# A change to a kernel

A Trainium2 kernel in raw Bass. Each change is traced through the code before it is run; then its result is given, and at the end why.

## The inputs

From the reference program:

~~~python
kernel_name = 'mk_conv_seq_d4_conv_nhwc768_r2_ee526c'
~~~

The reference program's inputs, by name, type and shape:

~~~text
x: float32 [2, 64, 64, 384]
L0_conv_w1: float32 [2, 8, 48, 48]
L0_conv_b1: float32 [2, 8, 48]
L0_conv_w2: float32 [2, 8, 48, 48]
L0_conv_b2: float32 [2, 8, 48]
L1_conv_ln1_g: float32 [384]
L1_conv_ln1_b: float32 [384]
L1_conv_ln2_g: float32 [384]
L1_conv_ln2_b: float32 [384]
L1_conv_w1: float32 [2, 8, 48, 48]
L1_conv_b1: float32 [2, 8, 48]
L1_conv_w2: float32 [2, 8, 48, 48]
L1_conv_b2: float32 [2, 8, 48]
L1_conv_mlp_w1: float32 [384, 1536]
L1_conv_mlp_b1: float32 [1536]
L1_conv_mlp_w2: float32 [1536, 384]
L1_conv_mlp_b2: float32 [384]
L2_conv_w1r: float32 [48, 48]
L2_conv_w1i: float32 [48, 48]
L2_conv_b1: float32 [48, 2]
L2_conv_w2r: float32 [48, 48]
L2_conv_w2i: float32 [48, 48]
L2_conv_b2: float32 [48, 2]
L3_conv_w1: float32 [8, 48, 48, 2]
L3_conv_b1: float32 [8, 48, 2]
L3_conv_w2: float32 [8, 48, 48, 2]
L3_conv_b2: float32 [8, 48, 2]
~~~

## The kernel

This version passes the check below. Parts that the changes do not touch are left out, as marked.

~~~python
from contextlib import ExitStack
import concourse.bass as bass
from concourse import mybir
ALU = mybir.AluOpType
ACT = mybir.ActivationFunctionType
F32 = mybir.dt.float32
F32R = mybir.dt.float32r
P = 128
BATCH, SIDE, CHANNELS = 2, 64, 384
BLOCKS, BLOCK = 8, 48
PAIR = 2 * BLOCK
PAIRS = CHANNELS // PAIR
HALF = SIDE // 2
HIDDEN = 4 * CHANNELS
KC, HC = CHANNELS // P, HIDDEN // P
TOKENS = 4 * P
TILES = BATCH * SIDE * SIDE // TOKENS
LAG = 2
WPART = 2 * CHANNELS
WPARTS = KC * HIDDEN // WPART
LAMBDA = 0.01
ONE_ROW = SIDE + BLOCK
ONE_GELU = 8.0
LN_EPS = 1e-5
LAYERS = 4
SPAN = BATCH * HALF
CHAN = 8
CHUNKS = BLOCK // CHAN
TWINS = CHUNKS // 2
PIECES = ((0, 0), (0, 1), (1, 1), (1, 0))
ROWCHUNK = 8
ROWCHUNKS = SIDE // ROWCHUNK
PARTS = 4
PART_ROWS = SIDE // PARTS
COLS = 8
RING = CHUNKS
AHEAD = 3
STATS = PAIRS + 1
SIGNS = 5
# ... lines 40 to 42 left out
ROWS = ONE_ROW + 1
MIX = SIDE + BLOCK
SECOND, BIAS = ROWS, ROWS + PAIR
W_COLS = BIAS + 1
MINUS = ROWS
READY_SECOND = MINUS + BLOCK
READY_BIAS = READY_SECOND + PAIR
W_ALL = READY_BIAS + 1
W_STEPS = 6
class Layer:
    def __init__(self, index, kh, forward, inverse, act, shrink, norm):
        self.index, self.kh, self.forward, self.inverse = index, kh, forward, inverse
        self.act, self.shrink, self.norm = act, shrink, norm
        self.full = kh == SIDE
        self.spread = 2 * BATCH if self.full else BATCH
        self.first_rows = 1 if self.full else 0
        sizes = [6, 8, 8, 8, 8, 8, 8, 6, 6] if self.full else [16] * 4
        starts = [sum(sizes[:n]) for n in range(len(sizes))]
        self.groups = list(zip(starts, sizes))
        self.n = len(sizes)
# ... lines 63 to 65 left out
    def column(self, slot):
        if slot >= SPAN:
            return slot - SPAN, C_D2B
        return slot, C_D2A if slot < BATCH else C_D2
LAYER = [Layer(0, SIDE, 1.0, 1.0 / SIDE, ACT.Relu, True, False),
         Layer(1, HALF, 1.0 / SIDE, 1.0, ACT.Gelu, False, True),
         Layer(2, SIDE, 1.0 / SIDE, 1.0, ACT.Relu, True, False),
         Layer(3, SIDE, 1.0 / SIDE, 1.0, ACT.Relu, True, False)]
SEGMENTS = [(0, BLOCKS), (BLOCKS, 2 * BLOCKS), (2 * BLOCKS, 4 * BLOCKS)]
UNITS = LAYERS * PAIRS
def layer_of(g):
    return LAYER[g // BLOCKS]
def groups_before(g):
    return sum(LAYER[n // BLOCKS].n for n in range(g))
def spread_before(g):
    return sum(LAYER[n // BLOCKS].n * LAYER[n // BLOCKS].spread for n in range(g))
def shrunk_before(g):
    return sum(LAYER[n // BLOCKS].n for n in range(g) if LAYER[n // BLOCKS].shrink)
def buffer_of(unit):
    return unit % 3 if unit < 2 * PAIRS else (unit - 2 * PAIRS) % 3
def uses_before(unit):
    return sum(buffer_of(n) == buffer_of(unit) for n in range(unit))
def rows_at(g, t):
    if not layer_of(g).full:
        return [(g - 2, 2 * t), (g - 2, 2 * t + 1)]
    if t == layer_of(g).n - 1:
        return [(g - 1, 0)]
    return [(g - 2, t + 1)] if t < ROWCHUNKS - 1 else []
def leads(g):
    return any(g == first for first, _ in SEGMENTS)
def z_before(g, k=0):
    return sum(TWINS * (2 if leads(n) else 4) for n in range(g)) + k * (2 if leads(g) else 4)
def z_shared_before(g, k=0):
    return sum(2 * TWINS for n in range(g) if leads(n)) + (2 * k if leads(g) else 0)
def at_slot(order, t):
    return [k for k, slot in enumerate(order) if slot == t]
def iterate(engine, count, body):
    body(0, False)
    with engine.Fori(1, count - 1) as i:
        body(i, False)
    body(count - 1, True)
def first_of(i):
    return isinstance(i, int) and i == 0
def wait_past(engine, semaphore, value):
    if not isinstance(value, int) or value > 0:
        engine.wait_ge(semaphore, value)
def build(nc, x, consts, spectral, lncols, ln1, cols, w1, w2, b2, out):
    with ExitStack() as ctx:
        def sb(name, shape):
            return ctx.enter_context(nc.sbuf_tensor(name, shape, F32))
        def sbr(name, shape):
            return ctx.enter_context(nc.sbuf_tensor(name, shape, F32R))
        def sem(name):
            return ctx.enter_context(nc.semaphore(name))
        after = [nc.dram_tensor(f"after_{n}", (BATCH, SIDE * SIDE, CHANNELS), F32).ap() for n in range(4)]
# ... lines 121 to 137 left out
        with ExitStack() as scope:
            def sb(name, shape, dtype=F32):
                return scope.enter_context(nc.sbuf_tensor(name, shape, dtype))
            xs.extend([sb("xs1", [P, SIDE, PAIR]), sb("xs2", [P, SIDE, PAIR])])
            with nc.sbuf_tensor("wraw", [P, WPART], F32) as wraw:
# ... lines 143 to 149 left out
            clamp = sb("clamp", [P, COLS * BLOCK])
# ... lines 151 to 153 left out
        with ExitStack() as scope:
            def sb(name, shape, dtype=F32):
                return scope.enter_context(nc.sbuf_tensor(name, shape, dtype))
# ... lines 157 to 159 left out
            with nc.sbuf_tensor("w1raw", [P, KC * HIDDEN], F32) as w1raw:
# ... lines 161 to 163 left out
            g = sb("g", [P, 2, TOKENS])
            sb("rest", [P, SIDE * PAIR - KC * HIDDEN - CHANNELS - 2 * TOKENS])
            xm = sb("xm", [P, 2, 4, CHANNELS])
            mt = sb("mt", [P, KC, TOKENS])
            sb("rest2", [P, SIDE * STATS * 6 + RING * CHAN * SIDE - 2 * 4 * CHANNELS - KC * TOKENS])
            with nc.sbuf_tensor("w2raw", [P, KC * HIDDEN], F32) as w2raw:
                pass
            w2l = sb("w2l", [P, KC * HIDDEN], F32R)
            w2h = sb("w2h", [P, KC * HIDDEN], F32R)
            gl = sb("gl", [P, 4, TOKENS], F32R)
            xh = sb("xh", [P, 2, 4, CHANNELS])
            mth[0] = sb("mth0", [P, KC, TOKENS], F32R)
            mtl[0] = sb("mtl0", [P, KC, TOKENS], F32R)
            gh = sb("gh", [P, 4, TOKENS], F32R)
        ps = ctx.enter_context(nc.psum_tensor("ps", [P, 8, 512], F32))
        F1_BANKS, F6_BANKS = (0, 1), (6, 7)
        F2_BANK, M1_BANK, M2_BANK, F5_BANK = 2, 3, 4, 5
        LAST_BANKS = (F5_BANK, M1_BANK)
        LEAD_BANKS = (F1_BANKS, F6_BANKS, F1_BANKS)
        TURN_BANKS, MM1_BANKS, MM2_BANKS = (6, 7), (4, 5), (0, 1, 2, 3)
        s_first, s_second, s_const, s_wts = sem("s_first"), sem("s_second"), sem("s_const"), sem("s_wts")
        x_loaded = [sem(f"x_loaded{n}") for n in range(3)]
        stored = [sem(f"stored{n}") for n in range(3)]
        x_first = sem("x_first")
        w_loaded, w_ready = [sem("w_loaded0"), sem("w_loaded1")], sem("w_ready")
        f1_done, f2_done, m1_done, m2_done = sem("f1_done"), sem("f2_done"), sem("m1_done"), sem("m2_done")
        f5_done, f6_done = sem("f5_done"), sem("f6_done")
        z_ready, zf_ready, h_ready = sem("z_ready"), sem("zf_ready"), sem("h_ready")
        clamped, u_ready, v_ready = sem("clamped"), sem("u_ready"), sem("v_ready")
        res_ready, gap_clear, u_clear = sem("res_ready"), sem("gap_clear"), sem("u_clear")
        u_imag, z_shared = sem("u_imag"), sem("z_shared")
        centred, xn_ready, rows_ready, sum_ready = sem("centred"), sem("xn_ready"), sem("rows_ready"), sem("sum_ready")
        gained, zf_part, u_part, col_ready = sem("gained"), sem("zf_part"), sem("u_part"), sem("col_ready")
# ... lines 197 to 209 left out
        def basis(col, width=P):
            return const[:, col:col + width]
        ident = basis(C_ID)
        LOADS = 16 * BATCH * PARTS
        TURN_AT = 8
        def image(a, b, first, rows, unit):
            i = unit % PAIRS
            return a[b].rearrange("(h w) c -> w h c", w=SIDE)[:, first:first + rows, i * PAIR:(i + 1) * PAIR]
        def residual(g, first, rows):
            n = g % 2
            return xs[buffer_of(g // 2)][:, first:first + rows, n * BLOCK:(n + 1) * BLOCK]
        def spectrum_piece(g, k, j, a, banks):
            first = 2 * k * CHAN + j
            to = z[a * SIDE:(a + 1) * SIDE, g % 2, :, first:first + 2 * CHAN - 1:2]
            data = ps[j * SIDE:(j + 1) * SIDE, banks[0]:banks[1] + 1, :]
            return (to.rearrange("p (k b) c -> p k b c", b=BATCH),
                    data.rearrange("p b (c a k) -> p a k b c", a=2, k=HALF)[:, a])
        def channels(g, k):
            first = g % 2 * BLOCK + k * CHAN
            return xs[buffer_of(g // 2)][:, :, first:first + CHAN].rearrange("p h c -> p c h")
        def tile_view(a, b, n):
            return a[b].rearrange("(n j w) c -> w n j c", w=SIDE, j=4)[:, bass.ds(n, 1)].rearrange("w o j c -> w (o j) c")
        block = ctx.enter_context(nc.Block())
        @block.sync
        def _(sp):
            def load_weights(unit):
                layer, i = unit // PAIRS, unit % PAIRS
                if unit >= 2:
                    sp.wait_ge(w_ready, W_STEPS * (unit - 1))
                sp.dma_start(wstage[:, unit % 2, :, :],
                             spectral[layer].rearrange("(g k) p n -> p g k n", k=2)[:, i]
                             ).then_inc(w_loaded[unit % 2], 16)
            def load_rows(unit, b, part, rows=PART_ROWS):
                first = part * PART_ROWS
                sp.dma_start(xs[buffer_of(unit)][b * SIDE:(b + 1) * SIDE, first:first + rows, :],
                             image(layer_in[unit // PAIRS], b, first, rows, unit)
                             ).then_inc(x_loaded[buffer_of(unit)], 16)
            def load_tile(r, n):
                for b in range(BATCH):
                    sp.dma_start(xm[b * SIDE:(b + 1) * SIDE, r], tile_view(after[1], b, n)).then_inc(m_loaded[r], 16)
            def load_unit(unit):
                for part in range(PARTS):
                    for b in range(BATCH):
                        load_rows(unit, b, part)
            def store_unit(unit):
                for part in range(PARTS):
                    sp.wait_ge(res_ready, ROWCHUNKS * (2 * unit + 1) + PART_ROWS // ROWCHUNK * (part + 1))
                    for b in range(BATCH):
                        sp.dma_start(image(layer_out[unit // PAIRS], b, part * PART_ROWS, PART_ROWS, unit),
# ... lines 259 to 264 left out
            def wait_stored(unit):
                sp.wait_ge(stored[buffer_of(unit)], LOADS * (uses_before(unit) + 1))
            def split_loads():
                for m in range(WPARTS):
                    if m:
                        sp.wait_ge(wpart_high, m)
                    sp.dma_start(wraw[:, :], w1[m // 2 * P:(m // 2 + 1) * P, m % 2 * WPART:(m % 2 + 1) * WPART]
                                 ).then_inc(wpart_loaded, 16)
            def units(first, last):
                load_weights(first + 2)
                for unit in range(first, last):
                    if unit == 2 * PAIRS - 1:
                        for n in range(PAIRS, 2 * PAIRS - 1):
                            wait_stored(n)
                        for b in range(BATCH):
                            sp.dma_start(xm[b * SIDE:(b + 1) * SIDE, 0, :, 0:CHANNELS - PAIR],
                                         tile_view(after[1], b, 0)[:, :, 0:CHANNELS - PAIR]).then_inc(m_loaded[0], 16)
                        sp.wait_ge(f2_done, groups_before(2 * BLOCKS))
                        sp.dma_start(w2raw[:, :].rearrange("p (k n) -> p k n", k=HC),
                                     w2.rearrange("(k p) n -> p k n", p=P)).then_inc(w2_loaded, 16)
# ... lines 285 to 342 left out
        def _(pe):
            def f1(g, k):
                L = layer_of(g)
                chunk = CHUNKS * g + 2 * k + 1
                if L.norm and g == BLOCKS:
                    pe.wait_ge(rows_ready, SIDE)
                elif L.norm:
                    pe.wait_ge(xn_ready, chunk - CHUNKS * (BLOCKS + 1) + 1)
                else:
                    pe.wait_ge(xt_ready, chunk + 1 - (CHUNKS * BLOCKS if L.index > 1 else 0))
                free = z_before(g, k - 1 if leads(g) and k == TWINS - 1 else k)
                shared = z_shared_before(g, k - 1 if k == TWINS - 1 else 0)
                if free:
                    pe.wait_ge(z_ready, free)
                if shared:
                    pe.wait_ge(z_shared, shared)
                banks = LEAD_BANKS[k] if leads(g) else F1_BANKS
                if leads(g) and g and k == 1:
                    pe.wait_ge(res_ready, ROWCHUNKS * g)
                for c in range(CHAN):
                    slot, first = (chunk - 1 + c // (CHAN // 2)) % RING, c % (CHAN // 2) * 2
                    for b in range(BATCH):
                        rows = slice(b * SIDE, (b + 1) * SIDE)
                        for j in range(2):
                            mm = pe.matmul(ps[j * SIDE:(j + 1) * SIDE, banks[b], c * SPAN:(c + 1) * SPAN],
                                           xn[rows, slot, first + j, :], const[rows, C_D1:C_D1 + SPAN],
                                           start=True, stop=True)
                mm.then_inc(f1_done, 1)
            def f2(g, t):
                L = layer_of(g)
                if t == 0:
                    pe.wait_ge(z_ready, z_before(g + 1))
                    if leads(g):
                        pe.wait_ge(z_shared, z_shared_before(g + 1))
                    if g == 0:
                        pe.wait_ge(s_second, 16)
                        pe.wait_ge(gap_clear, 1)
                start, size = L.groups[t]
                for n in range(size):
                    slot, col = L.column(start + n)
                    for a in range(2):
                        mm = pe.matmul(ps[a * SIDE:a * SIDE + BLOCK, F2_BANK, n * L.kh:(n + 1) * L.kh],
                                       z[:, g % 2, slot, :], basis(col + a * SIDE, L.kh), start=True, stop=True)
                mm.then_inc(f2_done, 1)
            def m1(g, t):
                L = layer_of(g)
                unit = g // 2
                if t == 0 and g % 2 == 0:
                    pe.wait_ge(w_ready, W_STEPS * (unit + 1))
                n = groups_before(g) + t
                pe.wait_ge(zf_ready, n + 1)
                width = L.groups[t][1] * L.kh
                for rows in (slice(0, SIDE), slice(SIDE, ROWS)):
                    mm = pe.matmul(ps[rows, M1_BANK, 0:width], w[unit % 2][0:MIX, g % 2, rows],
                                   zf[0:MIX, n % 2, 0:width], start=True, stop=True)
                mm.then_inc(m1_done, 1)
            def m2(g, t):
                L = layer_of(g)
                n = groups_before(g) + t
                pe.wait_ge(h_ready, n + 1)
                if n >= 1:
                    pe.wait_ge(u_ready, spread_before(g) + L.spread * t)
                mix = w[g // 2 % 2]
                start, size = L.groups[t]
                if L.full:
                    for c in range(size):
                        p, b = c // BATCH, c % BATCH
                        col = READY_SECOND if start + c < SPAN else MINUS
                        mm = pe.matmul(ps[b * SIDE:(b + 1) * SIDE, M2_BANK, p * PAIR:(p + 1) * PAIR],
                                       h[0:ROWS, n % 2, c * SIDE:(c + 1) * SIDE],
                                       mix[0:ROWS, g % 2, col:col + PAIR], start=True, stop=True)
                    mm.then_inc(m2_done, 1)
                    return
                before = (g - BLOCKS) * L.n + t
                if before:
                    pe.wait_ge(u_imag, BATCH * before)
                for q in range(size // BATCH):
                    for a in range(2):
                        col = READY_SECOND + a * BLOCK
                        mm = pe.matmul(ps[a * SIDE:(a + 1) * SIDE, M2_BANK, q * BLOCK:(q + 1) * BLOCK],
                                       h[0:ROWS, n % 2, q * SIDE:(q + 1) * SIDE],
                                       mix[0:ROWS, g % 2, col:col + BLOCK], start=True, stop=True)
                mm.then_inc(m2_done, 1)
            def f5(g, k, bank=F5_BANK, reuse=1):
                L = layer_of(g)
                n = CHUNKS * g + k
                if k == 0:
                    if g == 0:
                        pe.wait_ge(s_const, 16)
                    pe.wait_ge(u_ready, spread_before(g + 1))
                    if L.norm:
                        pe.wait_ge(u_imag, BATCH * L.n * (g - BLOCKS + 1))
                    if L.norm and g % BLOCKS < 2:
                        pe.wait_ge(u_clear, 2)
                if n >= reuse:
                    pe.wait_ge(v_ready, n + 1 - reuse)
                for c in range(CHAN):
                    for a in range(2):
                        mm = pe.matmul(ps[a * SIDE:(a + 1) * SIDE, bank, c * SIDE:(c + 1) * SIDE],
                                       u[:, g % 2, k * CHAN + c, BATCH * a:BATCH * a + SPAN],
                                       basis((C_D5 if L.full else C_D5H) + a * SIDE, SIDE),
                                       start=True, stop=True)
                mm.then_inc(f5_done, 1)
            def f6(g, k):
                n = ROWCHUNKS * g + k
                if k == 0:
                    pe.wait_ge(v_ready, CHUNKS * (g + 1))
                if n >= 2:
                    pe.wait_ge(res_ready, n - 1)
                rows = slice(k * ROWCHUNK, (k + 1) * ROWCHUNK)
                for a in range(2):
                    mm = pe.matmul(ps[a * SIDE:(a + 1) * SIDE, F6_BANKS[n % 2], 0:ROWCHUNK * BLOCK],
                                   basis(C_D6 + a * SIDE, SIDE), v[:, g % 2, rows, :].rearrange("p h c -> p (h c)"),
                                   start=True, stop=True)
                mm.then_inc(f6_done, 1)
            def spectral(first, last):
                for k in range(TWINS):
                    f1(first, k)
                for g in range(first, last):
                    L = layer_of(g)
                    for t in range(L.n):
                        if t:
                            m1(g, t - 1)
                        elif g > first:
                            m1(g - 1, layer_of(g - 1).n - 1)
                        rows = [r for r in rows_at(g, t) if r[0] >= first]
                        ahead = at_slot(L.f1_at, t) if g + 1 < last else []
                        behind = at_slot(L.f5_at, t) if g > first else []
                        for r in rows[0:1]:
                            f6(*r)
                        f2(g, t)
                        for k in ahead[0:1]:
                            f1(g + 1, k)
                        for k in behind[0:1]:
                            f5(g - 1, k)
                        for r in rows[1:]:
                            f6(*r)
                        for k in ahead[1:]:
                            f1(g + 1, k)
                        for k in behind[1:]:
                            f5(g - 1, k)
                        if t:
                            m2(g, t - 1)
                        elif g > first:
                            m2(g - 1, layer_of(g - 1).n - 1)
                g = last - 1
                m1(g, layer_of(g).n - 1)
                for k in range(L.first_rows, 4):
                    f6(g - 1, k)
                m2(g, layer_of(g).n - 1)
                f6(g - 1, 4)
                for k in range(CHUNKS):
                    if k < 3:
                        f6(g - 1, 5 + k)
                    f5(g, k, LAST_BANKS[k % 2], 2)
                for k in range(ROWCHUNKS):
                    f6(g, k)
            def turn(r, i, k):
                if k == 0:
                    pe.wait_ge(xh_ready, 4 * (r + 1) + i * 8)
                if k >= 2:
                    pe.wait_ge(mt_ready, KC * r + k - 1 + i * (2 * KC))
                for j in range(4):
                    mm = pe.transpose(ps[:, TURN_BANKS[k % 2], j * P:(j + 1) * P],
                                      xh[:, r, j, k * P:(k + 1) * P], ident)
                mm.then_inc(turned, 1)
            def token_mlp():
                def first(r, i, n):
# ... lines 511 to 516 left out
                    for k in range(KC):
                        at = slice(k * HIDDEN + n * P, k * HIDDEN + (n + 1) * P)
                        for m, (a, b) in enumerate([(w1h, mth), (w1h, mtl), (w1l, mth)]):
                            mm = pe.matmul(ps[:, MM1_BANKS[n % 2], :], a[:, at], b[r][:, k, :],
                                           start=k == 0 and m == 0, stop=k == KC - 1 and m == 2)
                    mm.then_inc(mm1_done, 1)
                def second(r, i, n):
                    pe.wait_ge(g_low, HC * r + n + 1 + i * (2 * HC))
# ... lines 525 to 529 left out
                    for j in range(4):
# ... lines 531 to 534 left out
                        if n == HC - 1:
                            mm.then_inc(mm2_done, 1)
                def tile(r, i, following):
                    for t in range(HC + LAG):
                        if t < HC:
                            first(r, i, t)
                        if 0 <= t - TURN_AT < KC and following:
                            turn(*following, t - TURN_AT)
                        if t >= LAG:
                            second(r, i, t - LAG)
                def body(i, last):
                    tile(0, i, (1, i))
                    tile(1, i, None if last else (0, i + 1))
# ... lines 548 to 557 left out
        def _(act):
            def f1(g, k, pieces):
                act.wait_ge(f1_done, TWINS * g + k + 1)
                banks = LEAD_BANKS[k] if leads(g) else F1_BANKS
                for j, a in pieces:
                    to, data = spectrum_piece(g, k, j, a, banks)
                    act.activation(to, data, ACT.Copy, scale=layer_of(g).forward).then_inc(z_ready, 1)
            def normalise_row(r):
                if r == 0:
                    act.wait_ge(f1_done, TWINS * BLOCKS)
                    act.wait_ge(x_loaded[buffer_of(PAIRS)], LOADS * (uses_before(PAIRS) + 1))
                if r % ROWCHUNK == 0:
                    act.wait_ge(rstd_ready, r // ROWCHUNK + 1)
                act.activation(xn[:, :, :, r], xs[buffer_of(PAIRS)][:, r, 0:BLOCK].rearrange("p (k c) -> p k c", c=CHAN),
                               ACT.Identity, scale=rstd[:, r:r + 1], bias=shift[:, r:r + 1]).then_inc(rows_ready, 1)
            def f2(g, t):
                L = layer_of(g)
                n = groups_before(g) + t
                act.wait_ge(f2_done, n + 1)
                width = L.groups[t][1] * L.kh
                to, data = zf[0:MIX, n % 2, 0:width], ps[0:MIX, F2_BANK, 0:width]
                if not L.norm:
                    act.activation(to, data, ACT.Copy).then_inc(zf_ready, 1)
                    return
                block = g - BLOCKS
                if g == BLOCKS and t == 0:
                    act.wait_ge(s_wts, 48)
                    act.wait_ge(col_ready, 1)
                done = act.activation(to, data, ACT.Identity, scale=lncol[0:MIX, 0, block:block + 1])
                if t:
                    done.then_inc(zf_ready, 1)
                else:
                    done.then_inc(zf_part, 1)
                    act.wait_ge(zf_part, block + 1)
                    step = slice(0, BATCH * L.kh, L.kh)
                    act.activation(zf[0:BLOCK, n % 2, step], ps[0:BLOCK, F2_BANK, step], ACT.Identity,
                                   scale=lncol[0:BLOCK, 0, block:block + 1],
                                   bias=lncol[0:BLOCK, 1, block:block + 1]).then_inc(zf_ready, 1)
            def m1(g, t):
                L = layer_of(g)
                n = groups_before(g) + t
                act.wait_ge(m1_done, n + 1)
                width = L.groups[t][1] * L.kh
                act.activation(h[0:ROWS, n % 2, 0:width], ps[0:ROWS, M1_BANK, 0:width],
                               L.act, bias=w[g // 2 % 2][0:ROWS, g % 2, READY_BIAS:W_ALL]).then_inc(h_ready, 1)
            def m2(g, t):
                L = layer_of(g)
                act.wait_ge(m2_done, groups_before(g) + t + 1)
                start, size = L.groups[t]
                for b in range(BATCH):
                    part = slice(SIDE + b * HALF, SIDE + (b + 1) * HALF)
                    act.activation(u[HALF:SIDE, g % 2, :, start + b:start + size:BATCH],
                                   ps[part, M2_BANK, 0:size // BATCH * BLOCK].rearrange("p (s c) -> p c s", c=BLOCK),
                                   ACT.Copy).then_inc(u_imag, 1)
            def f5(g, k, bank=F5_BANK):
                act.wait_ge(f5_done, CHUNKS * g + k + 1)
                if k == 0 and g >= 2:
                    act.wait_ge(f6_done, ROWCHUNKS * (g - 1))
                act.activation(v[:, g % 2, :, k * CHAN:(k + 1) * CHAN],
                               ps[:, bank, :].rearrange("p (c h) -> p h c", h=SIDE), ACT.Copy,
                               scale=layer_of(g).inverse).then_inc(v_ready, 1)
            def split(m):
                act.wait_ge(wpart_loaded, 16 * (m + 1))
                act.activation(w1h[:, m * WPART:(m + 1) * WPART], wraw[:, :], ACT.Copy).then_inc(wpart_high, 1)
            def spectral(first, last):
                if LAYER[first // BLOCKS].norm:
                    for r in range(SIDE):
                        normalise_row(r)
                for k in range(TWINS):
                    f1(first, k, PIECES[0:2])
                for g in range(first, last):
                    L = layer_of(g)
                    for t in range(L.n):
                        late = at_slot(L.f1_at, t - 1) if g + 1 < last else []
                        ahead = at_slot(L.f1_at, t) if g + 1 < last else []
                        behind = at_slot(L.f5_at, t) if g > first else []
                        for k in late:
                            f1(g + 1, k, PIECES[2:3])
                        if t:
                            m1(g, t - 1)
                        elif g > first:
                            m1(g - 1, layer_of(g - 1).n - 1)
                        for k in late:
                            f1(g + 1, k, PIECES[3:4])
                        f2(g, t)
                        for k in ahead:
                            f1(g + 1, k, PIECES[0:2])
                        for k in behind:
                            f5(g - 1, k)
                        if L.norm and t:
                            m2(g, t - 1)
                        elif L.norm and g > first:
                            m2(g - 1, L.n - 1)
                        if g == 1 and 1 <= t <= WPARTS:
                            split(t - 1)
                g = last - 1
                m1(g, layer_of(g).n - 1)
                if layer_of(g).norm:
                    m2(g, layer_of(g).n - 1)
                for k in range(CHUNKS):
                    f5(g, k, LAST_BANKS[k % 2])
            def turn(r, i, k):
                if r == 0 and k == 0 and first_of(i):
                    act.wait_ge(s_wts, 48)
                act.wait_ge(turned, KC * r + k + 1 + i * (2 * KC))
                act.activation(mt[:, k, :], ps[:, TURN_BANKS[k % 2], :], ACT.Identity,
                               scale=colp[:, HC + k:HC + k + 1],
                               bias=colp[:, HC + KC + k:HC + KC + k + 1]).then_inc(mt_ready, 1)
            def token_mlp():
                def first(r, i, n):
                    act.wait_ge(mm1_done, HC * r + n + 1 + i * (2 * HC))
                    wait_past(act, g_low, HC * r + n - 1 + i * (2 * HC))
                    act.activation(g[:, n % 2, :], ps[:, MM1_BANKS[n % 2], :], ACT.Gelu,
                                   bias=colp[:, n:n + 1]).then_inc(g_ready, 1)
                    act.wait_ge(g_ready, HC * r + n + 1 + i * (2 * HC))
                    act.activation(gh[:, n % 4, :], g[:, n % 2, :], ACT.Copy).then_inc(g_high, 1)
                def tile(r, i, following):
                    for t in range(HC):
                        first(r, i, t)
                        if 0 <= t - TURN_AT < KC and following:
                            turn(*following, t - TURN_AT)
                def body(i, last):
                    tile(0, i, (1, i))
                    tile(1, i, None if last else (0, i + 1))
                def split_second(n):
                    at = slice(n * CHANNELS, (n + 1) * CHANNELS)
                    act.activation(w2h[:, at], w2raw[:, at], ACT.Copy).then_inc(w2_high, 1)
                act.wait_ge(res_ready, ROWCHUNKS * (2 * BLOCKS - 1) + 1)
                act.activation(xm[:, 0, :, CHANNELS - PAIR:], xs[buffer_of(2 * PAIRS - 1)][:, 0:4, :],
                               ACT.Copy).then_inc(head_copied, 1)
                act.wait_ge(w2_loaded, 16)
# ... lines 689 to 695 left out
                act.wait_ge(om_ready, 4 * TILES)
                act.activation(xs[buffer_of(2 * PAIRS)][:, SIDE - 4:, :], om[:, 1, :, 0:PAIR],
                               ACT.Copy).then_inc(tail_copied, 1)
            spectral(*SEGMENTS[0])
            spectral(*SEGMENTS[1])
            token_mlp()
            spectral(*SEGMENTS[2])
        @block.vector
        def _(dve):
            def f1(g, k):
                dve.wait_ge(f1_done, TWINS * g + k + 1)
                for j, a in PIECES[2:4]:
                    to, data = spectrum_piece(g, k, j, a, LEAD_BANKS[k])
                    dve.tensor_scalar(to, data, layer_of(g).forward, None, ALU.mult).then_inc(z_shared, 1)
            def m2(g, t):
                L = layer_of(g)
                dve.wait_ge(m2_done, groups_before(g) + t + 1)
                start, size = L.groups[t]
                if L.full:
                    pairs = size // BATCH
                    part, data = clamp[:, 0:pairs * PAIR], ps[:, M2_BANK, 0:pairs * PAIR]
                    dve.tensor_scalar(part, data, LAMBDA, -LAMBDA, ALU.min, ALU.max).then_inc(clamped, 1)
                    dve.wait_ge(clamped, shrunk_before(g) + t + 1)
                    for b, a in ((0, 0), (0, 1), (1, 1), (1, 0)):
                        mine, to = slice(b * SIDE, (b + 1) * SIDE), slice(a * SIDE, (a + 1) * SIDE)
                        whole, limited = (d[mine].rearrange("p (s a c) -> p a c s", a=2, c=BLOCK)[:, a]
                                          for d in (data, part))
                        dve.tensor_tensor(u[to, g % 2, :, start + b:start + size:BATCH], whole, limited,
                                          ALU.subtract).then_inc(u_ready, 1)
                    return
                for b in range(BATCH):
                    data = ps[b * HALF:(b + 1) * HALF, M2_BANK, 0:size // BATCH * BLOCK]
                    dve.tensor_copy(u[0:HALF, g % 2, :, start + b:start + size:BATCH],
                                    data.rearrange("p (s c) -> p c s", c=BLOCK)).then_inc(u_ready if t else u_part, 1)
                if t == 0:
                    block = g - BLOCKS
                    if block == 0:
                        dve.wait_ge(s_wts, 48)
                    dve.wait_ge(u_part, BATCH * (block + 1))
                    mean = u[0:1, g % 2, :, 0:BATCH]
                    offset = lnrow[0:1, 1, block * BLOCK:(block + 1) * BLOCK].unsqueeze(2).to_broadcast([1, BLOCK, BATCH])
                    dve.scalar_tensor_tensor(mean, offset, float(SIDE), mean, ALU.mult, ALU.add).then_inc(u_ready, BATCH)
            def f6(g, k):
                n = ROWCHUNKS * g + k
                L = layer_of(g)
                if L.norm and k == 0:
                    dve.wait_ge(sum_ready, CHUNKS * (g - BLOCKS + 1))
                dve.wait_ge(f6_done, n + 1)
                to = residual(g, k * ROWCHUNK, ROWCHUNK)
                dve.tensor_tensor(to, ps[:, F6_BANKS[n % 2], 0:ROWCHUNK * BLOCK].rearrange("p (h c) -> p h c", c=BLOCK),
                                  to, ALU.add).then_inc(res_ready, 1)
                last = g >= BLOCKS - 2
                if L.index == 0 and (g % 2 or last):
                    dve.wait_ge(res_ready, n + 1)
                    if g == 1 and k == 0:
                        dve.wait_ge(wpart_high, WPARTS)
                    for r in range(k * ROWCHUNK, (k + 1) * ROWCHUNK):
                        data = xs[buffer_of(g // 2)][:, r, :]
                        if last:
                            data = data[:, g % 2 * BLOCK:(g % 2 + 1) * BLOCK]
                        dve.bn_stats(st[:, r, g - PAIRS + 1 if last else g // 2, :], data).then_inc(st_done, 1)
                    if g == BLOCKS - 1:
                        dve.wait_ge(st_done, (STATS - 1) * SIDE + (k + 1) * ROWCHUNK)
                        for r in range(k * ROWCHUNK, (k + 1) * ROWCHUNK):
                            dve.bn_aggr(mv[:, r, :], st[:, r].rearrange("p a b -> p (a b)")).then_inc(mv_ready, 1)
            def centre(n):
                g, k = BLOCKS + n // CHUNKS, n % CHUNKS
                unit = g // 2
                if n == CHUNKS:
                    dve.wait_ge(mv_ready, SIDE)
                    dve.wait_ge(rstd_ready, ROWCHUNKS)
                    dve.wait_ge(x_loaded[buffer_of(unit)], LOADS * (uses_before(unit) + 1))
                if k == 0 and g % 2 == 0:
                    dve.wait_ge(x_loaded[buffer_of(unit)], LOADS * (uses_before(unit) + 1))
                dve.wait_ge(sum_ready, n - RING + 1)
                to = xn[:, n % RING]
                mean = mv[:, :, 0].unsqueeze(1).to_broadcast([P, CHAN, SIDE])
                dve.tensor_tensor(to, channels(g, k), mean, ALU.subtract).then_inc(centred, 1)
                dve.wait_ge(centred, n - CHUNKS + 1)
                dve.tensor_tensor(to, to, rstd[:, :].unsqueeze(1).to_broadcast([P, CHAN, SIDE]),
                                  ALU.mult).then_inc(xn_ready, 1)
            def split_first(n):
                if n == 0:
                    dve.wait_ge(w1_loaded, 16)
                    dve.wait_ge(wpart_high, WPARTS)
                low, raw, high = (a[:, :].rearrange("p (k n) -> p k n", k=KC)[:, :, n * P:(n + 1) * P]
                                  for a in (w1l, w1raw, w1h))
                dve.tensor_tensor(low, raw, high, ALU.subtract).then_inc(w1_low, 1)
            def spectral(first, last):
                norm = LAYER[first // BLOCKS].norm
                if norm:
                    for n in range(CHUNKS, CHUNKS + AHEAD):
                        centre(n)
                for k in range(TWINS):
                    f1(first, k)
                for g in range(first, last):
                    L = layer_of(g)
                    for t in range(L.n):
                        rows = [r for r in rows_at(g, t) if r[0] >= first]
                        ahead = [CHUNKS * (g + 1 - first) + k + AHEAD for k in at_slot(L.centre_at, t)] if norm else []
                        ahead = [n for n in ahead if n < CHUNKS * (last - first)]
                        for r in rows[0:1]:
                            f6(*r)
                        for n in ahead[0:1]:
                            centre(n)
                        for r in rows[1:]:
                            f6(*r)
                        for n in ahead[1:]:
                            centre(n)
                        if t:
                            m2(g, t - 1)
                        elif g > first:
                            m2(g - 1, layer_of(g - 1).n - 1)
                        if norm:
                            n = 2 * (L.n * (g - last + 2) + t) - L.n
                            if 0 <= n < HC:
                                split_first(n)
                                split_first(n + 1)
                g = last - 1
                for k in range(L.first_rows, 4):
                    f6(g - 1, k)
                m2(g, layer_of(g).n - 1)
                for k in range(4, ROWCHUNKS):
                    f6(g - 1, k)
                for k in range(ROWCHUNKS):
                    f6(g, k)
                    if norm and k == 2:
                        dve.wait_ge(head_copied, 1)
                        statistics(0, 0)
                if norm:
                    normalise(0, 0)
            def statistics(r, i):
                dve.wait_ge(m_loaded[r], 16 * BATCH + i * (16 * BATCH))
                for j in range(4):
                    dve.bn_stats(stat[:, j, :], xm[:, r, j, :]).then_inc(st2_done, 1)
                dve.wait_ge(st2_done, 4 * (r + 1) + i * 8)
                dve.tensor_copy(counts[:, :], stat[:, :, 0])
                for j in range(4):
                    dve.bn_aggr(mv2[:, r, j, :], stat[:, j, :]).then_inc(mv2_ready, 1)
            def normalise(r, i):
                dve.wait_ge(mv2_ready, 4 * (r + 1) + i * 8)
                dve.wait_ge(rstd2_ready, r + 1 + i * 2)
                for j in range(4):
                    dve.tensor_scalar(xh[:, r, j, :], xm[:, r, j, :], mv2[:, r, j, 0:1], rstd2[:, r, j:j + 1],
                                      ALU.subtract, ALU.mult).then_inc(xh_ready, 1)
            def split_input(r, i, k):
                if r == 1 and k == 0 and first_of(i):
                    dve.wait_ge(stored[buffer_of(2 * PAIRS - 1)], LOADS * (uses_before(2 * PAIRS - 1) + 1))
                dve.wait_ge(mt_ready, KC * r + k + 1 + i * (2 * KC))
                dve.tensor_copy(mth[r][:, k, :], mt[:, k, :]).then_inc(mt_high, 1)
                dve.wait_ge(mt_high, KC * r + k + 1 + i * (2 * KC))
                dve.tensor_tensor(mtl[r][:, k, :], mt[:, k, :], mth[r][:, k, :],
                                  ALU.subtract).then_inc(mt_low, 1)
            def split_second(n):
                dve.wait_ge(w2_high, n + 1)
                at = slice(n * CHANNELS, (n + 1) * CHANNELS)
                dve.tensor_tensor(w2l[:, at], w2raw[:, at], w2h[:, at], ALU.subtract).then_inc(w2_low, 1)
            def token_mlp():
                def split_hidden(r, i, n):
                    dve.wait_ge(g_high, HC * r + n + 1 + i * (2 * HC))
                    dve.tensor_tensor(gl[:, n % 4, :], g[:, n % 2, :], gh[:, n % 4, :],
                                      ALU.subtract).then_inc(g_low, 1)
                def results(r, i):
                    dve.wait_ge(skip_ready, r + 1 + i * 2)
                    wait_past(dve, m_stored[r], i * (16 * BATCH))
                    for j in range(4):
                        dve.wait_ge(mm2_done, 4 * r + j + 1 + i * 8)
                        dve.tensor_tensor(om[:, r, j, :], ps[:, MM2_BANKS[j], 0:CHANNELS], xm[:, r, j, :],
                                          ALU.add).then_inc(om_ready, 1)
# ... lines 865 to 877 left out
                def body(i, last):
                    tile(0, i, (1, i))
                    tile(1, i, None if last else (0, i + 1))
                for k in range(KC):
                    split_input(0, 0, k)
                iterate(dve, TILES // 2, body)
            dve.memset(ps[HALF:SIDE, F2_BANK, :], 0.0).then_inc(gap_clear, 1)
            spectral(*SEGMENTS[0])
            spectral(*SEGMENTS[1])
            token_mlp()
            dve.wait_ge(om_ready, 4 * TILES)
            dve.memset(ps[HALF:SIDE, F2_BANK, :], 0.0).then_inc(gap_clear, 1)
            spectral(*SEGMENTS[2])
        @block.gpsimd
        def _(pool):
            pool.memset(power[:, :], -0.5).then_inc(rs_step, 1)
            pool.memset(eps[:, :], LN_EPS).then_inc(rs_step, 1)
            def weights(unit):
                gelu = LAYER[unit // PAIRS].act == ACT.Gelu
                pool.wait_ge(w_loaded[unit % 2], 16 * (unit // 2 + 1))
                if unit >= 2:
                    pool.wait_ge(m2_done, groups_before(2 * unit - 2))
                n = unit % 2
                imag = SECOND + BLOCK
                src, to = wstage[0:MIX, n], w[n][0:MIX]
                one, row = wstage[0:ROWS, n], w[n][0:ROWS]
                minus = const[0:MIX, C_SIGN:C_SIGN + 1].unsqueeze(1).to_broadcast([MIX, 2, SIDE])
                pool.tensor_tensor(to[:, :, 0:SIDE], src[:, :, 0:SIDE], minus, ALU.mult).then_inc(w_ready, 1)
                pool.tensor_copy(to[:, :, SIDE:ROWS], src[:, :, SIDE:ROWS]).then_inc(w_ready, 1)
                real = C_SIGN + (2 if gelu else 1)
                ready_imag = READY_SECOND + BLOCK
# ... lines 909 to 931 left out
            def keep(n):
                g, k = BLOCKS + n // CHUNKS, n % CHUNKS
                data, channel = channels(g, k), n * CHAN
                pool.wait_ge(f1_done, TWINS * BLOCKS + n // 2 + 1)
                scale = lnrow[:, 0, channel:channel + CHAN].unsqueeze(2).to_broadcast([P, CHAN, SIDE])
                pool.tensor_tensor(xn[:, n % RING], xn[:, n % RING], scale, ALU.mult).then_inc(gained, 1)
                pool.wait_ge(gained, n + 1)
                pool.tensor_tensor(data, data, xn[:, n % RING], ALU.add).then_inc(sum_ready, 1)
            def root(k):
                at = slice(k * ROWCHUNK, (k + 1) * ROWCHUNK)
                pool.wait_ge(mv_ready, (k + 1) * ROWCHUNK)
                pool.tensor_tensor(rstd[:, at], mv[:, at, 1], eps[:, :].to_broadcast([P, ROWCHUNK]), ALU.add).then_inc(rs_step, 1)
                pool.tensor_scalar(shift[:, at], mv[:, at, 0], -1.0, None, ALU.mult).then_inc(rs_step, 1)
                pool.wait_ge(rs_step, 4 + 3 * k)
                pool.tensor_tensor(rstd[:, at], rstd[:, at], power[:, :].to_broadcast([P, ROWCHUNK]), ALU.pow).then_inc(rs_step, 1)
                pool.wait_ge(rs_step, 5 + 3 * k)
                pool.tensor_tensor(shift[:, at], shift[:, at], rstd[:, at], ALU.mult).then_inc(rstd_ready, 1)
# ... lines 949 to 961 left out
            def spectral(first, last):
                for g in range(first, last):
                    for k in range(CHUNKS):
                        if layer_of(g).norm:
                            keep(CHUNKS * (g - first) + k)
                        else:
                            turn(g, k)
                    if g % 2 and g > first + 1 and g + 1 < 4 * BLOCKS:
                        weights((g + 1) // 2)
                    if g == 0:
                        pool.wait_ge(s_second, 16)
                        weights(0)
                    if g == 1:
                        weights(1)
# ... lines 976 to 989 left out
def host_constants():
# ... lines 991 to 995 left out
    d1 = np.tile(col.reshape(SIDE, SPAN), (BATCH, 1))
# ... lines 997 to 1018 left out
        for to in range(2):
# ... lines 1020 to 1025 left out
def ln_columns(g, b):
    import numpy as np
    t = np.zeros((P, 2, BLOCKS), np.float32)
    for row in range(2):
        t[row * SIDE:row * SIDE + BLOCK, 0] = g.reshape(BLOCKS, BLOCK).T
    t[0:BLOCK, 1] = b.reshape(BLOCKS, BLOCK).T
    return t
def kernel(**inputs):
# ... lines 1034 to 1037 left out
    def all_blocks(t):
        return np.broadcast_to(t, (BLOCKS,) + t.shape)
# ... lines 1040 to 1062 left out
    args = [nc.dram_tensor(k, t.shape, mybir.dt.from_np(t.dtype), kind="ExternalInput").ap() for k, t in arrays.items()]
    out = nc.dram_tensor("out", (BATCH, SIDE * SIDE, CHANNELS), F32, kind="ExternalOutput").ap()
# ... lines 1065 to 1068 left out
~~~

## The check

Each version is built for the chip and then run in the instruction-level simulator with its race detector on. The run must end, and the outputs must be finite and agree with the reference within bounds. A version can fail by a data race, a semaphore race, a deadlock, NaN or inf, wrong values, a read of memory that it has not written, or a refusal by the build. The simulator fills memory that was never written with NaN and refuses most reads of bytes that still belong to an earlier tile.

## Change 1, to the kernel above

~~~diff
--- before.py
+++ after.py
@@ -77,8 +77,21 @@
     return LAYER[g // BLOCKS]
 def groups_before(g):
     return sum(LAYER[n // BLOCKS].n for n in range(g))
-def spread_before(g):
-    return sum(LAYER[n // BLOCKS].n * LAYER[n // BLOCKS].spread for n in range(g))
+GROUPS = [(g, t) for g in range(LAYERS * BLOCKS) for t in range(LAYER[g // BLOCKS].n)]
+def spread_of(count):
+    return sum(layer_of(g).spread for g, _ in GROUPS[:count])
+def imag_of(count):
+    return sum(BATCH for g, _ in GROUPS[:count] if layer_of(g).norm)
+def drains(g, k):
+    last = [b for _, b in SEGMENTS if g < b][0]
+    return g == last - 1 or g == last - 2 and k >= layer_of(g).first_rows
+ROW_CHUNKS = [(g, k) for g in range(LAYERS * BLOCKS) for k in range(ROWCHUNKS)]
+def row_bank(g, k):
+    return 1 if drains(g, k) and k % 2 else 0
+def rows_to_clear(g, k):
+    n = ROWCHUNKS * g + k
+    earlier = [m for m in range(n) if row_bank(*ROW_CHUNKS[m]) == row_bank(g, k)]
+    return earlier[-1] + 1 if earlier else 0
 def shrunk_before(g):
     return sum(LAYER[n // BLOCKS].n for n in range(g) if LAYER[n // BLOCKS].shrink)
 def buffer_of(unit):
@@ -176,10 +189,10 @@
             mtl[0] = sb("mtl0", [P, KC, TOKENS], F32R)
             gh = sb("gh", [P, 4, TOKENS], F32R)
         ps = ctx.enter_context(nc.psum_tensor("ps", [P, 8, 512], F32))
-        F1_BANKS, F6_BANKS = (0, 1), (6, 7)
-        F2_BANK, M1_BANK, M2_BANK, F5_BANK = 2, 3, 4, 5
+        F1_BANKS, M2_BANKS, F6_BANKS = (0, 1), (4, 7), (6, 0)
+        F2_BANK, M1_BANK, F5_BANK = 2, 3, 5
         LAST_BANKS = (F5_BANK, M1_BANK)
-        LEAD_BANKS = (F1_BANKS, F6_BANKS, F1_BANKS)
+        LEAD_BANKS = (F1_BANKS, (6, 7), F1_BANKS)
         TURN_BANKS, MM1_BANKS, MM2_BANKS = (6, 7), (4, 5), (0, 1, 2, 3)
         s_first, s_second, s_const, s_wts = sem("s_first"), sem("s_second"), sem("s_const"), sem("s_wts")
         x_loaded = [sem(f"x_loaded{n}") for n in range(3)]
@@ -400,26 +413,26 @@
                 L = layer_of(g)
                 n = groups_before(g) + t
                 pe.wait_ge(h_ready, n + 1)
-                if n >= 1:
-                    pe.wait_ge(u_ready, spread_before(g) + L.spread * t)
+                if n >= 2:
+                    pe.wait_ge(u_ready, spread_of(n - 1))
+                bank = M2_BANKS[n % 2]
                 mix = w[g // 2 % 2]
                 start, size = L.groups[t]
                 if L.full:
                     for c in range(size):
                         p, b = c // BATCH, c % BATCH
                         col = READY_SECOND if start + c < SPAN else MINUS
-                        mm = pe.matmul(ps[b * SIDE:(b + 1) * SIDE, M2_BANK, p * PAIR:(p + 1) * PAIR],
+                        mm = pe.matmul(ps[b * SIDE:(b + 1) * SIDE, bank, p * PAIR:(p + 1) * PAIR],
                                        h[0:ROWS, n % 2, c * SIDE:(c + 1) * SIDE],
                                        mix[0:ROWS, g % 2, col:col + PAIR], start=True, stop=True)
                     mm.then_inc(m2_done, 1)
                     return
-                before = (g - BLOCKS) * L.n + t
-                if before:
-                    pe.wait_ge(u_imag, BATCH * before)
+                if imag_of(n - 1):
+                    pe.wait_ge(u_imag, imag_of(n - 1))
                 for q in range(size // BATCH):
                     for a in range(2):
                         col = READY_SECOND + a * BLOCK
-                        mm = pe.matmul(ps[a * SIDE:(a + 1) * SIDE, M2_BANK, q * BLOCK:(q + 1) * BLOCK],
+                        mm = pe.matmul(ps[a * SIDE:(a + 1) * SIDE, bank, q * BLOCK:(q + 1) * BLOCK],
                                        h[0:ROWS, n % 2, q * SIDE:(q + 1) * SIDE],
                                        mix[0:ROWS, g % 2, col:col + BLOCK], start=True, stop=True)
                 mm.then_inc(m2_done, 1)
@@ -429,9 +442,9 @@
                 if k == 0:
                     if g == 0:
                         pe.wait_ge(s_const, 16)
-                    pe.wait_ge(u_ready, spread_before(g + 1))
+                    pe.wait_ge(u_ready, spread_of(groups_before(g + 1)))
                     if L.norm:
-                        pe.wait_ge(u_imag, BATCH * L.n * (g - BLOCKS + 1))
+                        pe.wait_ge(u_imag, imag_of(groups_before(g + 1)))
                     if L.norm and g % BLOCKS < 2:
                         pe.wait_ge(u_clear, 2)
                 if n >= reuse:
@@ -447,11 +460,12 @@
                 n = ROWCHUNKS * g + k
                 if k == 0:
                     pe.wait_ge(v_ready, CHUNKS * (g + 1))
-                if n >= 2:
-                    pe.wait_ge(res_ready, n - 1)
+                clear = rows_to_clear(g, k)
+                if clear:
+                    pe.wait_ge(res_ready, clear)
                 rows = slice(k * ROWCHUNK, (k + 1) * ROWCHUNK)
                 for a in range(2):
-                    mm = pe.matmul(ps[a * SIDE:(a + 1) * SIDE, F6_BANKS[n % 2], 0:ROWCHUNK * BLOCK],
+                    mm = pe.matmul(ps[a * SIDE:(a + 1) * SIDE, F6_BANKS[row_bank(g, k)], 0:ROWCHUNK * BLOCK],
                                    basis(C_D6 + a * SIDE, SIDE), v[:, g % 2, rows, :].rearrange("p h c -> p (h c)"),
                                    start=True, stop=True)
                 mm.then_inc(f6_done, 1)
@@ -603,11 +617,12 @@
             def m2(g, t):
                 L = layer_of(g)
                 act.wait_ge(m2_done, groups_before(g) + t + 1)
+                bank = M2_BANKS[(groups_before(g) + t) % 2]
                 start, size = L.groups[t]
                 for b in range(BATCH):
                     part = slice(SIDE + b * HALF, SIDE + (b + 1) * HALF)
                     act.activation(u[HALF:SIDE, g % 2, :, start + b:start + size:BATCH],
-                                   ps[part, M2_BANK, 0:size // BATCH * BLOCK].rearrange("p (s c) -> p c s", c=BLOCK),
+                                   ps[part, bank, 0:size // BATCH * BLOCK].rearrange("p (s c) -> p c s", c=BLOCK),
                                    ACT.Copy).then_inc(u_imag, 1)
             def f5(g, k, bank=F5_BANK):
                 act.wait_ge(f5_done, CHUNKS * g + k + 1)
@@ -637,9 +652,9 @@
                             m1(g, t - 1)
                         elif g > first:
                             m1(g - 1, layer_of(g - 1).n - 1)
+                        f2(g, t)
                         for k in late:
                             f1(g + 1, k, PIECES[3:4])
-                        f2(g, t)
                         for k in ahead:
                             f1(g + 1, k, PIECES[0:2])
                         for k in behind:
@@ -710,10 +725,11 @@
             def m2(g, t):
                 L = layer_of(g)
                 dve.wait_ge(m2_done, groups_before(g) + t + 1)
+                bank = M2_BANKS[(groups_before(g) + t) % 2]
                 start, size = L.groups[t]
                 if L.full:
                     pairs = size // BATCH
-                    part, data = clamp[:, 0:pairs * PAIR], ps[:, M2_BANK, 0:pairs * PAIR]
+                    part, data = clamp[:, 0:pairs * PAIR], ps[:, bank, 0:pairs * PAIR]
                     dve.tensor_scalar(part, data, LAMBDA, -LAMBDA, ALU.min, ALU.max).then_inc(clamped, 1)
                     dve.wait_ge(clamped, shrunk_before(g) + t + 1)
                     for b, a in ((0, 0), (0, 1), (1, 1), (1, 0)):
@@ -724,7 +740,7 @@
                                           ALU.subtract).then_inc(u_ready, 1)
                     return
                 for b in range(BATCH):
-                    data = ps[b * HALF:(b + 1) * HALF, M2_BANK, 0:size // BATCH * BLOCK]
+                    data = ps[b * HALF:(b + 1) * HALF, bank, 0:size // BATCH * BLOCK]
                     dve.tensor_copy(u[0:HALF, g % 2, :, start + b:start + size:BATCH],
                                     data.rearrange("p (s c) -> p c s", c=BLOCK)).then_inc(u_ready if t else u_part, 1)
                 if t == 0:
@@ -742,7 +758,7 @@
                     dve.wait_ge(sum_ready, CHUNKS * (g - BLOCKS + 1))
                 dve.wait_ge(f6_done, n + 1)
                 to = residual(g, k * ROWCHUNK, ROWCHUNK)
-                dve.tensor_tensor(to, ps[:, F6_BANKS[n % 2], 0:ROWCHUNK * BLOCK].rearrange("p (h c) -> p h c", c=BLOCK),
+                dve.tensor_tensor(to, ps[:, F6_BANKS[row_bank(g, k)], 0:ROWCHUNK * BLOCK].rearrange("p (h c) -> p h c", c=BLOCK),
                                   to, ALU.add).then_inc(res_ready, 1)
                 last = g >= BLOCKS - 2
                 if L.index == 0 and (g % 2 or last):
@@ -783,11 +799,11 @@
                 dve.tensor_tensor(low, raw, high, ALU.subtract).then_inc(w1_low, 1)
             def spectral(first, last):
                 norm = LAYER[first // BLOCKS].norm
+                for k in range(TWINS):
+                    f1(first, k)
                 if norm:
                     for n in range(CHUNKS, CHUNKS + AHEAD):
                         centre(n)
-                for k in range(TWINS):
-                    f1(first, k)
                 for g in range(first, last):
                     L = layer_of(g)
                     for t in range(L.n):
~~~

### Trace

1. Hunks in order.
 - Helpers: `spread_before` goes. `GROUPS`, `spread_of`, `imag_of`, `drains`, `row_bank`, `rows_to_clear` come.
 - Banks: M2 has (4,7), F6 has (6,0), lead twin 1 keeps literal (6,7).
 - PE `m2`: bank n%2, waits on `u_ready`/`u_imag` one group looser.
 - PE `f5`: same totals, new helpers.
 - PE `f6`: bank by `row_bank`, wait `rows_to_clear`.
 - ACT `m2`: bank n%2. ACT `spectral`: `f2(g,t)` goes ahead of the late `PIECES[3:4]`.
 - DVE `m2`, `f6`: the same banks. DVE `spectral`: lead `f1` goes ahead of the three `centre` calls.
 No SBUF space changes.

2. Does `m2` wait for the right reader? Group n writes `M2_BANKS[n % 2]`, last used by n-2. `spread_of(n - 1)` sums groups 0..n-2. For full layers each adds 4: n=2 waits 4 (group 0), n=3 waits 8 (group 1), n=71 waits 280 (groups 0..69). n=0 and 1 have fresh M2 use. In layer 1 each group adds 2: t=0 gives its two through `then_inc(u_ready, BATCH)`, t≥1 by two copies. `imag_of(n-1)` at n=72 and 73 is 0, at n=74 it is 2, which is ACT's reads of group 72. Readers compute `(groups_before(g) + t) % 2`, the same parity. The waits fit the two-bank scheme.

3. `f5` totals: `spread_of(groups_before(g+1))` equals the old `spread_before(g+1)`. For g=8 `imag_of(76)` = 8, and the old form gives 2·4·1 = 8. Equal.

4. Bank 7 is also a lead F1 bank. At g=0, `f1(0,1)` writes banks 6 and 7. PE's `f2(0,0)` waits for all of `z_ready` and `z_shared`, and `m2(0,1)`, the first on bank 7, is issued later. At g=8, the earlier M2 reads are covered because PE's `f5(7,0)` waited for the whole of `u_ready`; at g=16, `f5(15,0)` waited for `u_ready` and `u_imag`. Bank 6 at g=8 is covered by `res_ready` ≥ 64.

5. F6 bank 0 belongs to F1 too. Only chunks with `drains` and odd k use it. With last=8: (6,1),(6,3),(6,5),(6,7),(7,1).. . In the full layers `rows_at(7,8)` gives (6,0), which is not a drain and uses bank 6; chunks 1..7 come in the tail. In layer 1 `rows_at` gives only g-2, so (14,0..7) all come in the tail, and `first_rows` is 0. The last F1 read of bank 0 in a segment is that of `f1(last-1, 2)`; `f2(last-1,0)` on PE waited `z_before(last)`, before any tail f6. So the missing wait at (6,1), where `rows_to_clear` is 0, is closed by that earlier wait.

6. Does the next segment's `f1` overwrite bank 0 before DVE reads (7,7)? PE's `f1(8,0)` waits `rows_ready` 64. ACT's rows wait `rstd_ready`, Pool waits `mv_ready`, and DVE's `bn_aggr` for k=7 follows `wait_ge(res_ready, n + 1)` with n=63. The chain reaches the read.

7. After segment 1, `MM2_BANKS` includes bank 0. `second` waits on `g_low`, which DVE raises after its f6(15,7). `turn` uses banks 6 and 7 after `xh_ready`, raised by DVE after its last f6, and `f5(15,0)` covered ACT's reads of bank 7. At segment 2 the lead banks are the old ones, so their handover from the token part is not altered; parts of `tile` are left out.

8. f6 reuse values: steady state has one bank, so n waits `res_ready` n. Tail of segment 0: (6,0) is n=48 in bank 6; (6,2) waits 49, (6,3) waits 50 for (6,1), (7,0) waits 55 for (6,6), (7,1) waits 56 for (6,7). DVE processes in rising n, so a count n names the earlier chunks completed.

9. Can the one-bank wait deadlock? Full layer, PE slot t: f6(g-2,t+1) waits for DVE's (g-2,t), done at the start of DVE slot t-1, which needs only PE work of slot t-1 and older. In layer 1 f6(2t+1) waits for DVE's f6(2t), first in DVE slot t, with PE having issued that f6 at the slot's start. f6(2t) waits for 2t-1, which follows `ahead[0]` of slot t-1 on DVE. That `centre` waits `sum_ready`, then Pool `keep`, then an `f1_done`. If the needed f1 came only in PE slot t the wait would cycle. `f1_at` and `centre_at` stand in left-out lines, so this is not decided by print; the needed f1 is up to six centre chunks behind, for k=3 or 4 it is `f1(g+1,0)`. Nothing printed shows a cycle.

10. ACT reorder: in slot t the late piece belongs to an f1 issued at t-1. PE reaches `f2(g,t)` with no wait on that last piece: before it come `m1(t-1)` (zf_ready) and f6 (`res_ready`). PE's next f1, which wants the piece's `z_ready`, follows f2. ACT `f2` writes zf[n%2] after its own `m1_done` n. No cycle, and the piece count is unchanged.

11. DVE reorder at segment 1: do lead reads need the centres? `f1(8,0..2)` wait `rows_ready`, `z_ready`, `z_shared` and `res_ready`, none from `centre`. `f1(8,2)` wants `z_shared` of twin 0, which DVE now gives sooner. `centre(6)` waits `sum_ready` 1, and keep(0) waits f1_done 25. The first consumer is `f1(9,0)`, later. Closed.

12. The looser m2 wait also used to order the single `clamp` buffer. Group n's `tensor_scalar` writes `clamp` while group n-1's four `tensor_tensor` read it, all on DVE, and `m2_done` n now proves only n-2. Is this write-after-read unordered? The same queue runs them; the Trainium skill calls that queue strict FIFO, with the next op not starting until the pipe empties, and measures stale data for read-after-write. That hazard has its `wait_ge(clamped, ...)`, and that wait for n-1 also separates the two clamp writes. A later write comes after the earlier reads.

13. h[n%2]: ACT writes it after `m1_done` n, and PE issued m2(n-2) before m1(n), with PE matmuls completing in program order. u[g%2]: `f5(g-2)` precedes m2(g,0) on PE. Both hold.

14. Weighing: banks 0 and 7 shared between uses are closed by the `f2` wait and the `rows_ready` chain. The riskiest new access is the `clamp` overwrite, closed by DVE's queue order; the second risk is the unseen layer 1 slot tables. The forecast is a pass.

Verdict before the run: it passes the check (chance of passing: 75 in 100).

### Result

The version failed with a data race.

~~~text
RaceCondition: Single-core race (core 0)
WRITE(clamp) without proper synchronization with prior op READ(clamp) which is DVE instruction #9, but this WRITE is only synchronized with DVE instructions through #8.
Prior Instruction I-20197 : DVE TensorTensor wait:S[clamped]>=1 out=[dt.float32@u_set:[[6336, 64], [66, 48], [2, 3]]] in=[dt.float32@ps_set+2048:[[4096, 64], [1, 48], [96, 3]], dt.float32@clamp_set:[[384, 64], [1, 48], [96, 3]]] op=AluOpType.subtract  update:S[u_ready]++1
Current Instruction I-20202 : DVE TensorScalarPtr wait:S[m2_done]>=2 out=[dt.float32@clamp_set:[[384, 128], [1, 384]]] in=[dt.float32@ps_set+3584:[[4096, 128], [1, 384]], 0.01, -0.01] op0=AluOpType.min reverse0=False op1=AluOpType.max reverse1=False apply_transpose=False is_tensor_scalar_addr=False is_scalar_tensor_tensor=False is_tensor_tensor_scan=False negate_second_output=False  update:S[clamped]++1
~~~

## Trying a fix

Step 12 meets this overwrite but wrongly clears it by queue order. In the message, DVE #9 is I-20197, group 0's first subtract: bank 4 (`ps` offset 2048), reading `clamp`. I-20202 is group 1's `tensor_scalar`: bank 7 (offset 3584), `m2_done` ≥ 2, writing the same `clamp`. The old PE wait put group 0's four `u_ready` counts before `m2(0,1)`, so `m2_done` also proved those reads finished. `if n >= 2` with `spread_of(n - 1)` waits for nothing at n=1, and later only for groups through n-2. `clamped` counts the `tensor_scalar`, not the four subtracts. The repair must make DVE wait for every earlier subtract before refilling `clamp`. A DVE wait on `u_ready` does so for all full layers; restoring PE's wait would undo the two banks, and a second buffer needs space.

~~~diff
--- before.py
+++ after.py
@@ -729,4 +729,5 @@
                 start, size = L.groups[t]
                 if L.full:
+                    wait_past(dve, u_ready, spread_of(groups_before(g) + t))
                     pairs = size // BATCH
                     part, data = clamp[:, 0:pairs * PAIR], ps[:, bank, 0:pairs * PAIR]
~~~

Before group n, DVE waits for `spread_of(n)`: 4 at group 1, 288 + 64 = 352 at n=104, where layer 2 starts. Only earlier DVE instructions raise `u_ready`, so the wait can always be met, and it covers all four `clamp` reads of group n-1. No space is added, and PE keeps two M2 banks. What remains is a second fault behind this first one, likeliest in layer 1's unprinted slot tables with the single F6 bank. Chance of passing: 80 in 100.

The patched version passed the check.

The pass confirms the cause and the cure: with every earlier `u_ready` increment observed before `clamp` is refilled, no second fault shows; the patched version was not run on a chip. M2 keeps its two banks and PE its looser wait. The wait puts into a semaphore an order that, by the model named below, the chip keeps anyway for the reported `tensor_scalar`. At layer 2's first group the count also includes layer 1's updates, which do not read `clamp`. No other printed place shows the slip.

## Why change 1 failed

The rule that decides comes from the message: a write after a read between two compute instructions of one engine, here DVE, counts as ordered only when the engine has proof that the read is complete, through a wait or an explicit drain, not by queue order. Before the change PE's wait passed that proof to DVE. Chip harm is not shown: by the Trainium skill's VectorE model this `tensor_scalar` is held until earlier Vector instructions finish, since it reads PSUM from partition 0 and the subtract before it from partition 64.

The trace in hindsight. Step 12 went wrong. It found the exact pair and the lost proof ("`m2_done` n now proves only n-2"), then closed it with "The same queue runs them" and "A later write comes after the earlier reads". It took strict FIFO and the emptying of the pipe as the proof that the check asks for, though it cited measured stale reads on that queue. Its remark that the `clamped` wait "separates the two clamp writes" is true, but says nothing of the four subtracts issued after that wait.

The code hinted at the checker's demand: `dve.wait_ge(clamped, ...)` orders two neighbouring DVE instructions, there for read-after-write.

Step 2 holds: it speaks of the PSUM banks alone, and does not ask what else the old wait proved. Step 14 named this overwrite as the riskiest access and still relied on queue order. The layer 1 slot tables, its second risk, caused no failure in the patched version.

To carry over. When a change loosens a cross-engine wait, list every buffer whose reuse that wait also proved, and check that each reuse is still ordered without it; between two compute instructions of DVE itself that takes an observed semaphore or an explicit drain, write-after-read included, since this checker does not accept DVE queue order.
